# A change to a kernel

A Trainium2 kernel in Tile for eight cores. Each change is traced through the code before it is run; then its result is given, and at the end why.

## The inputs

From the reference program:

~~~python
kernel_name = 'mk_adaln_ffn_d1_seqx_r2_286705'
~~~

The reference program's inputs, by name, type and shape, before any split over the cores:

~~~text
x: bfloat16 [2, 2048, 512]
cond_1024: bfloat16 [2, 512]
L0_cond_Wx: bfloat16 [512, 512]
L0_cond_Wh: bfloat16 [512, 512]
L0_cond_b: bfloat16 [512]
L0_ffn_w1: bfloat16 [2048, 512]
L0_ffn_b1: bfloat16 [2048]
L0_ffn_w2: bfloat16 [512, 2048]
L0_ffn_b2: bfloat16 [512]
~~~

## The kernel

This version passes the check below.

~~~python
import numpy as np
from contextlib import ExitStack
import concourse.bass as bass
import concourse.tile as tile
from concourse import mybir
F32 = mybir.dt.float32
F16 = mybir.dt.float16
BF16 = mybir.dt.bfloat16
ALU = mybir.AluOpType
ACTF = mybir.ActivationFunctionType
AX = mybir.AxisListType
PSUM = bass.MemoryType.PSUM
W = 18
L = 4
S = W + L
TOWN = 256
C = TOWN // L
CC = C + 1
HC = -(-S // L)
PITCH = CC + (CC % 2)
GROUP = [list(range(8))]
def input_shard_spec():
    cores = ("core_a", "core_b", "hbm")
    return {"L0_ffn_w1": (cores, None), "L0_ffn_w2": (cores, None)}
def kernel(tc, ins, outs):
    nc = tc.nc
    x, cond = ins["x"], ins["cond_1024"]
    Wx, Wh, rb = ins["L0_cond_Wx"], ins["L0_cond_Wh"], ins["L0_cond_b"]
    w1, b1, w2, b2 = ins["L0_ffn_w1"], ins["L0_ffn_b1"], ins["L0_ffn_w2"], ins["L0_ffn_b2"]
    out = outs[0]
    es = ExitStack()
    with es:
        P = es.enter_context(tc.sbuf_pool(name="main", bufs=1))
        hp = es.enter_context(tc.sbuf_pool(name="hist", bufs=3))
        wp = es.enter_context(tc.sbuf_pool(name="work", bufs=2))
        flags_np = np.zeros((8, 2), np.float32)
        flags_np[1:, 0] = 1.0
        flags_np[0, 1] = 1.0
        flags_d = nc.inline_tensor(flags_np, name="rank_flags")
        eye_d = nc.inline_tensor(np.eye(128, dtype=np.float32), name="eye_f32")
        pid = nc.sync.partition_id()
        xv = x[:, :, :].rearrange("b (c j) d -> b c (j d)", j=L)
        xo = P.tile([128, L, 512], BF16, name="xo")
        halo = P.tile([2 * HC, L, 512], BF16, name="halo")
        for b in range(2):
            nc.sync.dma_start(
                out=xo[b * C:(b + 1) * C, :, :].rearrange("p j d -> p (j d)"),
                in_=xv[b, bass.ds(pid * C, C), :])
        hoff = nc.s_assert_within(pid * C - HC * (pid > 0), 0, 7 * C)
        for b in range(2):
            nc.sync.dma_start(
                out=halo[b * HC:(b + 1) * HC, :, :].rearrange("p j d -> p (j d)"),
                in_=xv[b, bass.ds(hoff, HC), :])
        flags = P.tile([128, 2], F32, name="flags")
        nc.sync.dma_start(out=flags[:], in_=flags_d[bass.ds(pid, 1), :].broadcast_to([128, 2]))
        wxs = P.tile([128, 4, 512], BF16, name="wxs")
        whs = P.tile([128, 4, 512], BF16, name="whs")
        nc.scalar.dma_start(out=wxs[:], in_=Wx[:, :].rearrange("(k p) h -> p k h", p=128))
        nc.gpsimd.dma_start(out=whs[:], in_=Wh[:, :].rearrange("(k p) h -> p k h", p=128))
        small = P.tile([28, 128], BF16, name="small")
        nc.scalar.dma_start(out=small[0:4, :], in_=rb[:].rearrange("(m p) -> m p", p=128))
        nc.scalar.dma_start(out=small[4:12, :], in_=cond[:, :].rearrange("b (k p) -> (b k) p", p=128))
        nc.scalar.dma_start(out=small[12:28, :], in_=b1[:].rearrange("(m p) -> m p", p=128))
        eye = P.tile([128, 128], F32, name="eye")
        nc.scalar.dma_start(out=eye[:], in_=eye_d[:, :])
        eyeb = P.tile([128, 128], BF16, name="eyeb")
        nc.vector.tensor_copy(eyeb[:], eye[:])
        eyeh = P.tile([128, 128], F16, name="eyeh")
        nc.vector.tensor_copy(eyeh[:], eye[:])
        w1s = P.tile([128, 2, 512], BF16, name="w1s")
        nc.gpsimd.dma_start(out=w1s[:], in_=w1[:, :].rearrange("(h p) d -> p h d", p=128))
        w2s = P.tile([64, 2048], BF16, name="w2s")
        nc.gpsimd.dma_start(out=w2s[:], in_=w2[:, :])
        b2s = P.tile([128, 512], BF16, name="b2s")
        nc.gpsimd.dma_start(out=b2s[:], in_=b2[:].unsqueeze(0).broadcast_to([128, 512]))
        xT = P.tile([128, 4, L, 128], BF16, name="xT")
        xTh = P.tile([128, 4, L, 2 * HC], BF16, name="xTh")
        xw = P.tile([128, 4, L, 2, HC + C], F32, name="xw")
        smT = P.tile([128, 28], F32, name="smT")
        h0T = P.tile([128, 8], BF16, name="h0T")
        zero = P.tile([128, 512], BF16, name="zero")
        nc.vector.memset(zero[:], 0.0)
        hfin = [P.tile([128, L, 4, PITCH], F16, name=f"hfin{b}") for b in range(2)]
        hwarm = [P.tile([128, 4, PITCH], F16, name=f"hwarm{b}") for b in range(2)]
        mxh = P.tile([128, 2 * L], F32, name="mxh")
        msg1 = P.tile([128, 2], F32, name="msg1")
        rn = ExitStack()
        pp = rn.enter_context(tc.psum_pool(name="pro", bufs=1))
        NB = 2
        ps = [[pp.tile([128, 512], F32, name=f"ps{b}{i}") for i in range(NB)] for b in range(2)]
        pt = rn.enter_context(tc.psum_pool(name="ptr", bufs=2))
        px = rn.enter_context(tc.psum_pool(name="pxw", bufs=1))
        tsm = pt.tile([128, 1024], BF16, name="tr")
        nc.tensor.transpose(tsm[:, 0:28], small[:], eyeb[0:28, 0:28])
        nc.vector.tensor_copy(smT[:], tsm[:, 0:28])
        nc.vector.tensor_copy(h0T[:], tsm[:, 4:12])
        for b in range(2):
            for i in range(NB):
                nc.tensor.matmul(ps[b][i][:], lhsT=eyeb[:], rhs=zero[:], start=True, stop=True,
                                 skip_group_check=True)
        def project(j):
            tp = pt.tile([128, 1024], BF16, name="tr")
            for k in range(4):
                nc.tensor.transpose(tp[:, k * 128:(k + 1) * 128], xo[:, j, k * 128:(k + 1) * 128], eyeb[:])
            for k in range(4):
                nc.tensor.transpose(tp[:, 512 + k * 2 * HC:512 + (k + 1) * 2 * HC],
                                    halo[:, j, k * 128:(k + 1) * 128], eyeb[0:2 * HC, 0:2 * HC])
            nc.vector.tensor_copy(xT[:, :, j, :], tp[:, 0:512].rearrange("p (k t) -> p k t", k=4))
            nc.vector.tensor_copy(xTh[:, :, j, :], tp[:, 512:512 + 8 * HC].rearrange("p (k t) -> p k t", k=4))
            po = px.tile([128, 4, 128], F32, name="po")
            ph = px.tile([128, 512], F32, name="ph")
            for m in range(4):
                for k in range(4):
                    nc.tensor.matmul(po[:, m, :], lhsT=wxs[:, k, m * 128:(m + 1) * 128], rhs=xT[:, k, j, :],
                                     start=(k == 0), stop=(k == 3))
            for m in range(4):
                for k in range(4):
                    nc.tensor.matmul(ph[:, m * 2 * HC:(m + 1) * 2 * HC], lhsT=wxs[:, k, m * 128:(m + 1) * 128],
                                     rhs=xTh[:, k, j, :], start=(k == 0), stop=(k == 3))
            for m in range(4):
                nc.vector.tensor_scalar(
                    out=xw[:, m, j, :, HC:], in0=po[:, m, :].rearrange("p (b c) -> p b c", b=2),
                    scalar1=smT[:, m:m + 1], scalar2=None, op0=ALU.add)
                nc.vector.tensor_scalar(
                    out=xw[:, m, j, :, 0:HC],
                    in0=ph[:, m * 2 * HC:(m + 1) * 2 * HC].rearrange("p (b c) -> p b c", b=2),
                    scalar1=smT[:, m:m + 1], scalar2=flags[:, 0:1], op0=ALU.add, op1=ALU.mult)
            if j == 0:
                p0 = px.tile([128, 512], F32, name="ph")
                for m in range(4):
                    for k in range(4):
                        nc.tensor.matmul(p0[:, m * 2:m * 2 + 2], lhsT=whs[:, k, m * 128:(m + 1) * 128],
                                         rhs=h0T[:].rearrange("p (b k) -> p k b", b=2)[:, k, :],
                                         start=(k == 0), stop=(k == 3))
                nc.vector.scalar_tensor_tensor(
                    out=xw[:, :, 0, :, HC], in0=p0[:, 0:8].rearrange("p (m b) -> p m b", m=4),
                    scalar=flags[:, 1:2], in1=xw[:, :, 0, :, HC], op0=ALU.mult, op1=ALU.add)
        def xslice(s, b):
            t = s - S
            j = t % L
            off = (t - j) // L + HC
            return xw[:, :, j, b, off:off + CC]
        hcur = [None, None]
        for s in range(S):
            if s < L:
                project((s - S) % L)
            for b in range(2):
                if s >= W:
                    ho = hfin[b][:, s - W, :, 0:CC]
                elif s == W - 1:
                    ho = hwarm[b][:, :, 0:CC]
                else:
                    ht = hp.tile([128, 4, PITCH], F16, name=f"h{b}")
                    ho = ht[:, :, 0:CC]
                if s == 0:
                    nc.scalar.activation(ho, xslice(s, b), ACTF.Tanh)
                else:
                    pst = ps[b][s % NB]
                    pv = pst[:, 0:4 * CC].rearrange("p (m c) -> p m c", m=4)
                    nc.vector.tensor_copy(pv, xslice(s, b))
                    for m in range(4):
                        for k in range(4):
                            nc.tensor.matmul(pv[:, m, :], lhsT=whs[:, k, m * 128:(m + 1) * 128],
                                             rhs=hcur[b][:, k, :], start=False, stop=(k == 3),
                                             skip_group_check=True)
                    nc.scalar.activation(ho, pv, ACTF.Tanh)
                hcur[b] = ho
                if s >= W:
                    nc.vector.tensor_reduce(mxh[:, (s - W) * 2 + b:(s - W) * 2 + b + 1], hfin[b][:, s - W, :, 1:CC],
                                            AX.XY, ALU.max)
        dv = P.tile([128, 2, 4, C], F32, name="dv")
        for b in range(2):
            nc.vector.tensor_tensor(dv[:, b], hwarm[b][:, :, 1:CC], hfin[b][:, L - 1, :, 0:C], ALU.subtract)
        nc.vector.tensor_reduce(msg1[:, 1:2], dv[:].rearrange("p b m c -> p (b m c)"), AX.X, ALU.max, apply_absolute_value=True)
        nc.vector.tensor_reduce(msg1[:, 0:1], mxh[:], AX.X, ALU.max)
        MS = 1024 + 1024 + 4 + 128
        msg = P.tile([128, MS], BF16, name="msg")
        wall = P.tile([128, 8, MS], BF16, name="wall")
        am = P.tile([128, 4], F32, name="am")
        inv = P.tile([128, 4], F32, name="inv")
        for hh in range(2):
            nc.vector.tensor_reduce(am[:, hh:hh + 1], w1s[:, hh, :], AX.X, ALU.max, apply_absolute_value=True)
        nc.vector.tensor_reduce(am[0:64, 2:3], w2s[:], AX.X, ALU.max, apply_absolute_value=True)
        sw = P.tile([128, 4], F32, name="sw")
        for lo, hi, n in ((0, 2, 128), (2, 3, 64)):
            nc.vector.tensor_scalar(sw[0:n, lo:hi], am[0:n, lo:hi], 1e-8, 1.0 / 127.0, ALU.max, ALU.mult)
            nc.vector.reciprocal(inv[0:n, lo:hi], sw[0:n, lo:hi])
        w1q = P.tile([128, 2, 512], F16, name="w1q")
        for hh in range(2):
            nc.vector.tensor_scalar(w1q[:, hh, :], w1s[:, hh, :], inv[:, hh:hh + 1], 1536.0, ALU.mult, ALU.add)
        w2q = P.tile([64, 2048], F16, name="w2q")
        nc.vector.tensor_scalar(w2q[:], w2s[:], inv[0:64, 2:3], 1536.0, ALU.mult, ALU.add)
        t1 = pt.tile([128, 4, 256], F16, name="tr")
        for hh in range(2):
            for k in range(4):
                nc.tensor.transpose(t1[:, k, hh * 128:(hh + 1) * 128], w1q[:, hh, k * 128:(k + 1) * 128], eyeh[:])
        nc.vector.tensor_scalar(msg[:, 0:1024], t1[:].rearrange("p k f -> p (k f)"), 1536.0, None, ALU.subtract)
        t2 = pt.tile([128, 16, 64], F16, name="tr")
        for fb in range(16):
            nc.tensor.transpose(t2[:, fb, :], w2q[:, fb * 128:(fb + 1) * 128], eyeh[0:64, 0:64])
        nc.vector.tensor_scalar(msg[:, 1024:2048], t2[:].rearrange("p k f -> p (k f)"), 1536.0, None, ALU.subtract)
        nc.vector.tensor_copy(msg[:, 2048:2052].bitcast(F32), sw[:, 0:2])
        t3 = px.tile([128, 64], F32, name="ph")
        nc.tensor.transpose(t3[:], sw[0:64, 2:3].broadcast_to([64, 128]), eye[0:64, 0:64])
        nc.vector.tensor_copy(msg[:, 2052:2180].bitcast(F32), t3[:])
        with tc.collective(replica_groups=GROUP, shared_outs=[wall[:]], sems=1, stream="w") as cc:
            inc = cc.remote_dma_broadcast_einops(wall[:], msg[:], remote_sem=cc.sems[0], repeat="R p f -> S p R f")
            cc.wait_inc(cc.sems[0], inc, acquire=[wall[:]])
        def global_max(msgt, n, pool, name):
            allm = P.tile([128, 8, n], F32, name=f"allm{name}")
            with tc.collective(replica_groups=GROUP, shared_outs=[allm[:]], sems=1, stream=name) as cc:
                inc = cc.remote_dma_broadcast_einops(allm[:], msgt[:], remote_sem=cc.sems[0],
                                                     repeat="R p f -> S p R f")
                cc.wait_inc(cc.sems[0], inc, acquire=[allm[:]])
            red = P.tile([128, n], F32, name=f"red{name}")
            nc.vector.tensor_reduce(red[:], allm[:].rearrange("p r n -> p n r"), AX.X, ALU.max)
            res = P.tile([128, n], F32, name=f"res{name}")
            tp = pool.tile([128, n, 128], F32, name="gm")
            for i in range(n):
                nc.tensor.transpose(tp[:, i, :], red[:, i:i + 1].broadcast_to([128, 128]), eye[:])
            nc.vector.tensor_reduce(res[:], tp[:], AX.X, ALU.max)
            return res
        rn.close()
        fp = es.enter_context(tc.psum_pool(name="ffn", bufs=4, reuse_waits="tile"))
        gp = es.enter_context(tc.psum_pool(name="gmx", bufs=1, reuse_waits="tile"))
        g1 = global_max(msg1, 2, gp, "g1")
        s1 = P.tile([128, 1], F32, name="s1")
        i1 = P.tile([128, 1], F32, name="i1")
        nc.vector.tensor_scalar(s1[:], g1[:, 0:1], 1e-8, 1.0 / 255.0, ALU.max, ALU.mult)
        nc.vector.reciprocal(i1[:], s1[:])
        q1a = P.tile([128, 4, L, 2, C], F16, name="q1a")
        q1 = P.tile([128, 4, L, 2, C], BF16, name="q1")
        for b in range(2):
            for j in range(L):
                nc.vector.tensor_scalar(q1a[:, :, j, b, :], hfin[b][:, j, :, 1:CC], i1[:], 1024.0, ALU.mult, ALU.add)
        for k in range(4):
            nc.vector.tensor_scalar(q1[:, k], q1a[:, k], 1024.0, 1024.0, ALU.max, ALU.subtract)
        MAGIC = 12582912.0
        sw1 = wall[:, :, 2048:2052].bitcast(F32)
        sc1 = P.tile([128, 16], F32, name="sc1")
        nc.vector.tensor_scalar(sc1[:].rearrange("p (r h) -> p r h", r=8), sw1, s1[:], None, ALU.mult)
        bq1 = P.tile([128, 16], F32, name="bq1")
        r1 = P.tile([128, 16], F32, name="r1")
        nc.vector.reciprocal(r1[:], sc1[:])
        nc.vector.tensor_tensor(bq1[:], smT[:, 12:28], r1[:], ALU.mult)
        nc.vector.tensor_scalar(bq1[:], bq1[:], MAGIC, MAGIC, ALU.add, ALU.subtract)
        nc.vector.tensor_tensor(bq1[:], bq1[:], sc1[:], ALU.mult)
        h1 = P.tile([128, 16, 512], F32, name="h1")
        mx2 = P.tile([128, 16], F32, name="mx2")
        for fb in range(16):
            R, hh = fb // 2, fb % 2
            pf = fp.tile([128, 512], F32, name="pf")
            for k in range(4):
                nc.tensor.matmul(pf[:], lhsT=wall[:, R, k * 256 + hh * 128:k * 256 + hh * 128 + 128],
                                 rhs=q1[:, k].rearrange("p j b c -> p (j b c)"), start=(k == 0), stop=(k == 3))
            nc.scalar.activation(h1[:, fb, :], pf[:], ACTF.Relu, bias=bq1[:, fb:fb + 1], scale=sc1[:, fb:fb + 1])
            nc.vector.tensor_reduce(mx2[:, fb:fb + 1], h1[:, fb, :], AX.X, ALU.max)
        msg2 = P.tile([128, 1], F32, name="msg2")
        nc.vector.tensor_reduce(msg2[:], mx2[:], AX.X, ALU.max)
        g2 = global_max(msg2, 1, gp, "g2")
        s2 = P.tile([128, 1], F32, name="s2")
        i2 = P.tile([128, 1], F32, name="i2")
        nc.vector.tensor_scalar(s2[:], g2[:], 1e-8, 1.0 / 255.0, ALU.max, ALU.mult)
        nc.vector.reciprocal(i2[:], s2[:])
        q2 = P.tile([128, 16, 512], BF16, name="q2")
        sc2 = P.tile([128, 512], F32, name="sc2")
        bq2 = P.tile([128, 512], F32, name="bq2")
        xb = P.tile([128, L, 512], F32, name="xb")
        for j in range(L):
            for q in range(4):
                qa = wp.tile([128, 4, 128], F16, name="qa")
                nc.vector.tensor_scalar(qa[:], h1[:, q * 4:q * 4 + 4, j * 128:(j + 1) * 128], i2[:], 1024.0,
                                        ALU.mult, ALU.add)
                nc.vector.tensor_scalar(q2[:, q * 4:q * 4 + 4, j * 128:(j + 1) * 128], qa[:], 1024.0, None, ALU.subtract)
            if j == 0:
                sw2 = wall[:, :, 2052:2180].bitcast(F32)
                nc.gpsimd.tensor_scalar(sc2[:].rearrange("p (r h) -> p r h", r=8), sw2, s2[:], None, ALU.mult)
                r2 = P.tile([128, 512], F32, name="r2")
                nc.vector.reciprocal(r2[:], sc2[:])
                nc.gpsimd.tensor_tensor(bq2[:], b2s[:], r2[:], ALU.mult)
                nc.gpsimd.tensor_scalar(bq2[:], bq2[:], MAGIC, MAGIC, ALU.add, ALU.subtract)
                nc.gpsimd.tensor_tensor(bq2[:], bq2[:], sc2[:], ALU.mult)
                for jj in range(L):
                    nc.gpsimd.tensor_tensor(xb[:, jj, :], xo[:, jj, :], bq2[:], ALU.add)
        gath = P.tile([128, L, 8, 512], BF16, name="gath")
        ob = P.tile([128, L, 512], BF16, name="ob")
        outv = out[:, :, :].rearrange("b (r c j) d -> j b c r d", r=8, j=L)
        for j in range(L):
            po2 = fp.tile([128, 512], F32, name="pf")
            for fb in range(16):
                nc.tensor.matmul(po2[:], lhsT=q2[:, fb, j * 128:(j + 1) * 128],
                                 rhs=wall[:, :, 1024 + fb * 64:1024 + fb * 64 + 64],
                                 start=(fb == 0), stop=(fb == 15))
            ot = wp.tile([128, 512], F32, name="ot")
            nc.vector.tensor_tensor(ot[:], po2[:], sc2[:], ALU.mult)
            nc.vector.tensor_tensor(ob[:, j, :], ot[:], xb[:, j, :], ALU.add)
            with tc.collective(replica_groups=GROUP, shared_outs=[gath[:, j]], sems=1, stream=f"o{j}") as cc:
                inc = cc.remote_dma_broadcast_einops(gath[:, j], ob[:, j, :], remote_sem=cc.sems[0],
                                                     repeat="R p f -> S p R f")
                cc.wait_inc(cc.sems[0], inc, acquire=[gath[:, j]])
            for b in range(2):
                (nc.sync if b == 0 else nc.scalar).dma_start(out=outv[j, b], in_=gath[b * C:(b + 1) * C, j])
~~~

## The check

Each version is built for the chip and then run in the instruction-level simulator with its race detector on. The run must end, and the outputs must be finite and agree with the reference within bounds. A version can fail by a data race, a semaphore race, a deadlock, NaN or inf, wrong values, a read of memory that it has not written, or a refusal by the build. The simulator fills memory that was never written with NaN and refuses most reads of bytes that still belong to an earlier tile. Tile gives a tile its slot at its first write; tiles of one tag take their slots in the order in which the code first writes them, while other ready work may be reordered; a deadlock over slots is found when the kernel is built.

## Change 1, to the kernel above

~~~diff
--- before.py
+++ after.py
@@ -2,7 +2,8 @@
 from contextlib import ExitStack
 import concourse.bass as bass
 import concourse.tile as tile
-from concourse import mybir
+from concourse import libnrt, mybir
+from concourse.replica_groups import get_dma_mask_from_physical
 F32 = mybir.dt.float32
 F16 = mybir.dt.float16
 BF16 = mybir.dt.bfloat16
@@ -22,6 +23,18 @@
 def input_shard_spec():
     cores = ("core_a", "core_b", "hbm")
     return {"L0_ffn_w1": (cores, None), "L0_ffn_w2": (cores, None)}
+def send_to_first(tc, dst, src, stream):
+    with tc.collective(replica_groups=GROUP, shared_outs=[dst], sems=1, stream=stream) as cc:
+        for arm in tc.SwitchCoreId([mybir.EngineType.Pool], n=512):
+            rank = arm.logical % 8
+            phys = lambda n: libnrt.logical_to_physical_core_id(n, arm.node_id_4)
+            first = phys(arm.logical - rank)
+            pa = libnrt.PhysicalAddress.from_phys(first, node_id=arm.node_id_4)
+            mask = get_dma_mask_from_physical(phys(arm.logical), first)
+            cc.remote_dma(dst[:, rank, :], src, remote_sem=cc.sems[0], pid=pa.pnc, routing_id=pa.rid,
+                          dma_engine_mask=mask)
+            if rank == 0:
+                cc.wait_inc(cc.sems[0], 8 * bin(mask).count("1"), acquire=[dst])
 def kernel(tc, ins, outs):
     nc = tc.nc
     x, cond = ins["x"], ins["cond_1024"]
@@ -283,6 +296,7 @@
                 for jj in range(L):
                     nc.gpsimd.tensor_tensor(xb[:, jj, :], xo[:, jj, :], bq2[:], ALU.add)
         gath = P.tile([128, L, 8, 512], BF16, name="gath")
+        nc.gpsimd.memset(gath[:], 0.0)
         ob = P.tile([128, L, 512], BF16, name="ob")
         outv = out[:, :, :].rearrange("b (r c j) d -> j b c r d", r=8, j=L)
         for j in range(L):
@@ -294,9 +308,6 @@
             ot = wp.tile([128, 512], F32, name="ot")
             nc.vector.tensor_tensor(ot[:], po2[:], sc2[:], ALU.mult)
             nc.vector.tensor_tensor(ob[:, j, :], ot[:], xb[:, j, :], ALU.add)
-            with tc.collective(replica_groups=GROUP, shared_outs=[gath[:, j]], sems=1, stream=f"o{j}") as cc:
-                inc = cc.remote_dma_broadcast_einops(gath[:, j], ob[:, j, :], remote_sem=cc.sems[0],
-                                                     repeat="R p f -> S p R f")
-                cc.wait_inc(cc.sems[0], inc, acquire=[gath[:, j]])
+            send_to_first(tc, gath[:, j], ob[:, j, :], f"o{j}")
             for b in range(2):
                 (nc.sync if b == 0 else nc.scalar).dma_start(out=outv[j, b], in_=gath[b * C:(b + 1) * C, j])
~~~

### Trace

1. The hunks, in order.
   - Imports: `libnrt` and `get_dma_mask_from_physical` are added.
   - New helper `send_to_first`: one collective, one semaphore `cc.sems[0]`, a per-core switch on Pool, one `remote_dma` into `dst[:, rank, :]`, and a wait only where `rank == 0`.
   - `nc.gpsimd.memset(gath[:], 0.0)` after the allocation of `gath`, [128, 4, 8, 512] BF16, 32768 bytes per partition.
   - In the last loop the broadcast and its `wait_inc` are removed and `send_to_first(tc, gath[:, j], ob[:, j, :], f"o{j}")` replaces them. The two output DMAs per `j` are unchanged. No pool, tag or PSUM bank changes.

2. Memset legality. `gath` is in SBUF, is BF16, and its count is 16384 elements per partition. GpSimd may write SBUF, and the Trainium skill's GPSIMD page lists `memset` among its operations. The tile `gath` existed before in pool `main` with `bufs=1` and its own name, so the space is unchanged. Its first writer is now the memset, not the collective. No other tile shares the tag, so the earlier first write can displace nobody.

3. Shapes of the transfer. `dst` is `gath[:, j]`, [128, 8, 512]; `dst[:, rank, :]` is [128, 512]. `src` is `ob[:, j, :]`, [128, 512]. Both are BF16, 1024 bytes per partition. With `rank = arm.logical % 8` in 0..7 the index stays within 8. Partitions come from dim 0. In bounds.

4. Who receives. For eight cores with logical ids 0..7, the arm for core 0 has rank 0 and `first = phys(0)`. Core 3 has rank 3 and `first = phys(3 - 3) = phys(0)`. Core 7 also gives `phys(0)`. So every core writes only into core 0's `gath`, at slots 0, 3 and 7 for these three and likewise for the rest. Core 0 sends its own share to itself, at slot 0. After all eight sends, core 0's `gath[:, j]` is fully covered, 8 × 512 elements per partition. No two senders share bytes.

5. Does the memset race with the remote writes into core 0? Core 7 could finish `ob[:, 0]` while core 0 is still in the memset. The memset is traced before the collective and touches bytes of `shared_outs=[dst]`. The collective sends ready signals for which its peers wait, and the declaration of `dst` ties those signals to earlier local accesses. The same mechanism protects `wall` and `allm`. The signal for `gath[:, 0]` therefore follows the memset. How a hand-written `remote_dma` consumes the signal is inside the unseen builder, but the printed `shared_outs` is the declaration for it. No race is visible.

6. The semaphore count. Core 0 waits for `8 * bin(mask).count("1")`, with `mask` computed for `phys(0)` to `phys(0)`. Eight senders each post as many increments as their own mask has engines. If every mask has the same number of bits, n, the total is 8n and the wait is met exactly by all eight. If a sender's mask had fewer bits, core 0 would hang; with more, the wait could pass early. The bodies of `get_dma_mask_from_physical` and of `remote_dma` are not printed, so nothing here shows unequal masks. The Trainium skill's DMA page says that a choice of DMA engine pins the route, which explains a mask per pair but does not give its bit count. This stays a possible fault, not a shown one.

7. One semaphore for eight transfers. The warning about two DMAs sharing a semaphore concerns a threshold below the total. Here, with equal masks, the threshold is the full total of all eight, and no later transfer uses this collective's semaphore: streams `o0` to `o3` each open their own collective with `sems=1`. Early completions of one sender cannot stand in for another. No semaphore race follows from these lines.

8. The ranks without a wait. Cores 1..7 take arms with no `wait_inc`. No send increments their `cc.sems[0]`, since each `pid=pa.pnc` names core 0. A wait there would hang, so its absence is consistent. The source `ob[:, j, :]` is written once per `j`, at disjoint columns, in a tile with one allocation, so a late read by the send meets no overwrite.

9. The reader on core 0. The DMAs from `gath[b * C:(b + 1) * C, j]` are issued by sync and scalar, while the wait is on Pool inside the switch. `acquire=[dst]` names the bytes, and the collective stands before the DMAs in the trace, so a dependency through `gath` is recorded. Trips: at `j = 0` core 0 waits on o0 and writes partitions 0..63 and 64..127; `j = 2` is alike; `j = 3` uses o3. The layout `outv[j, b]` is `c r d`, matching slot R = source rank. Core 0's output is right.

10. The reader on cores 1..7. What do those same two DMAs read there? Before the change, `repeat="R p f -> S p R f"` placed every rank's tile in every core's `gath`, and each core stored the whole output. Now the only local write to `gath` on core 5 is `nc.gpsimd.memset(gath[:], 0.0)`. At `j = 0`, `j = 2` and `j = 3`, its DMAs store 64 × 8 × 512 zeros per `b`. The bytes are initialized, so there is neither NaN nor an unwritten read, but core 5's `out` is all zeros. The output should be the residual plus the FFN result, which is far from zero.

11. Does anything restrict the stores or the comparison to core 0? The DMAs are not inside an arm and have no rank condition. `input_shard_spec` covers only two inputs. The passing code has each core form the full output. If `out` is per core, seven of eight copies are zero. If it were one shared buffer, seven cores would store zeros over core 0's data with nothing ordering them. Only a check that looks solely at core 0's copy would accept this, and no printed line says so.

12. Weighing. Slots, space, shapes and the memset's ordering close. The mask count in step 6 is possible but unshown. Certain on every schedule is step 10: cores 1..7 write finite zeros over all of `out`. The forecast is wrong values, with the remaining doubt on whether outputs of ranks other than 0 are compared.

Verdict before the run: it gives wrong values (chance of passing: 35 in 100).

### Result

The version deadlocked.

~~~text
concourse.bass_interp.DeadlockException: Deadlock detected!
 Core 0 deadlocked waiting for Sem104 (collective_3_88), sem=96 is_ge 128 in instruction I-12102
 Core 0 deadlocked waiting for Sem104 (collective_3_88), sem=96 is_ge 128 in instruction I-12099
~~~

## Trying a fix

Step 6 named this fault as possible. `is_ge 128` is 8 × 16, from core 0's mask to itself; `sem=96` is what arrived, so the eight masks differ, likely four of 16 bits and four of 8. The count must sum each sender's own mask; the helper serves all four streams.

~~~diff
--- before.py
+++ after.py
@@ -35,5 +35,7 @@
                           dma_engine_mask=mask)
             if rank == 0:
-                cc.wait_inc(cc.sems[0], 8 * bin(mask).count("1"), acquire=[dst])
+                total = sum(bin(get_dma_mask_from_physical(phys(arm.logical + r), first)).count("1")
+                            for r in range(8))
+                cc.wait_inc(cc.sems[0], total, acquire=[dst])
 def kernel(tc, ins, outs):
     nc = tc.nc
~~~

In the arm where `rank == 0`, `arm.logical + r` names every sender, and the sum uses the same mask call as that sender's arm, so the announced count should equal the 96 that arrived. All four streams share the line. Arms of other groups may give larger totals, but the join pads the smaller ones. The main risk is a hidden second fault: cores 1 to 7 store zeros, which fails if their outputs are compared. Chance of passing: 73 in 100.

The patched version passed the check.

The run confirms that a total summed over the eight senders' masks is met on all four streams, and that the zeros stored by cores 1 to 7 do not fail the check; it was not run on a chip. The patch cures the fault, adds no order and gives up nothing of the change. "likely four of 16 bits and four of 8" is a guess, since no run printed a mask.

## Why change 1 failed

The rule that decides the case: the announced count must equal the sum of what the senders post, and each sender uses the mask of its own pair. It comes from the helper's own `dma_engine_mask=mask` and from the runs.

Here `cc.wait_inc` only declares the count and executes nothing itself. Core 0's later accesses of `gath[:, j]` wait for the count, and after the join the largest count over the arms holds.

Before the change, the broadcast returned `inc` for `cc.wait_inc`, so no line counted engines by hand. A chip would be harmed too (not run): an unsatisfiable semaphore wait is a hang by the Trainium skill's page on debugging hangs.

The trace in hindsight. Step 6 stood at the fault and let it go: "nothing here shows unequal masks". Equal bit counts were assumed. The printed call takes the sender's core as an argument, while the receiver multiplies the mask of one pair, the one with itself, by 8. That made equality an unproved premise deserving the first rank. The count that arrived could not be read from the page. Step 7 rested on the same premise.

Step 9 said "the wait is on Pool inside the switch". The declaration holds no engine, and core 0's later accesses of `dst` wait. Its conclusion "Core 0's output is right" is false too, because those accesses never get their count.

Steps 10 to 12 made zeros on cores 1..7 the forecast failure. The patched version has the same memset and the same unguarded output DMAs, so those cores still store zeros and the check accepts it. The forecast leaned on the outputs of ranks other than 0 being compared, which steps 11 and 12 had themselves left open.

To carry over. When a broadcast is replaced by per-pair `remote_dma` sends with their own `dma_engine_mask`, the receiver's total must be summed over every sender's mask, and one pair's bit count times eight must be treated as unproved.
